# Audio tower: mel features, linear attention, shared expert and routed experts

A Trainium2 kernel in raw Bass, and a series of changes to it. Each change is traced through the code, then its result is given.

Three phases run one after another, each with one hand-written instruction stream per engine, ordered by counting semaphores. The tower phase handles 32 groups of 500 tokens; `skewed` software-pipelines them, so that one step works on several consecutive groups, with many buffers doubled by group parity and eight PSUM banks shared among the stages. Many products are kept near fp32 by splitting each operand into a high and a low float32r part and summing the cross products. The shared phase runs a gated expert over every group while VectorE and TensorE search the router scores for each expert's threshold. The experts phase gathers 2000 tokens for each of 16 experts, in four groups of 500, and applies that expert's weights, which are double-buffered by expert parity.

## The inputs

The reference program's inputs, by name, type and shape:

~~~text
x: float32 [64, 40000]
L0_tok_mel_filters: float32 [40, 51]
L0_tok_dct: float32 [13, 40]
L0_tok_w_proj: float32 [13, 192]
L0_tok_b_proj: float32 [192]
L0_attn_W_qkv: float32 [192, 576]
L0_attn_W_out: float32 [192, 192]
L0_attn_b_out: float32 [192]
L0_ffn_gate_weight: float32 [16, 192]
L0_ffn_Wg: float32 [16, 768, 192]
L0_ffn_Wu: float32 [16, 768, 192]
L0_ffn_Wd: float32 [16, 192, 768]
L0_ffn_Ws_g: float32 [384, 192]
L0_ffn_Ws_u: float32 [384, 192]
L0_ffn_Ws_d: float32 [192, 384]
~~~

## The kernel

This version passes the check below. Parts that the changes do not touch are left out, as marked.

~~~python
from collections import namedtuple
from contextlib import ExitStack
import concourse.bass as bass
from concourse import mybir
F32 = mybir.dt.float32
F32R = mybir.dt.float32r
BF16 = mybir.dt.bfloat16
I32 = mybir.dt.int32
U32 = mybir.dt.uint32
ALU = mybir.AluOpType
ACT = mybir.ActivationFunctionType
BATCH, FRAMES, FRAME = 64, 250, 100
BINS = 2 * (FRAME // 2 + 1)
MEL = 40
D = 192
DA, DB = 128, 64
HEADS, DH = 12, 16
EXPERTS = 16
FE, FS = 768, 384
TOKENS = BATCH * FRAMES
CAP = 2000
P = 125
TILES = TOKENS // P
GT = 4
G = GT * P
GROUPS = TOKENS // G
ROW = D + EXPERTS
CHUNKS = 128 // EXPERTS
CT = TILES // CHUNKS
CLEN = CT * P
EPS_LOG, EPS_LN, EPS_ATT = 1e-6, 1e-5, 1e-6
ROUND = float(3 << 22)
Group = namedtuple("Group", "n half par known")
def wait(eng, sem, per, g, off=0, less=0):
    if g.known and per * (g.n - less) + off <= 0:
        return
    eng.wait_ge(sem, (g.n - less) * per + off)
def apart(eng):
    eng.nop(nofuse=True)
def wait_alone(eng, *which, **how):
    wait(eng, *which, **how)
    apart(eng)
def skewed(eng, step):
    STAGES, FIRST = 5, 6
    def groups(n, half, par, known):
        out = []
        for s in range(STAGES):
            gpar = (par - s) % 2
            gh = half + (par - s - gpar) // 2
            out.append(Group(n - s, gh, gpar, known) if not known or 0 <= n - s < GROUPS else None)
        return out
    for it in range(FIRST):
        step(groups(it, it // 2, it % 2, True))
    with eng.Fori(0, (GROUPS - FIRST) // 2) as i:
        for par in range(2):
            step(groups(i * 2 + (FIRST + par), i + FIRST // 2, par, False))
    for it in range(GROUPS, GROUPS + STAGES - 1):
        step(groups(it, it // 2, it % 2, True))
def tower_phase(nc, io, resident):
    scores_tm, ident = resident["scores_tm"], resident["ident"]
    with ExitStack() as ctx:
        def sb(name, shape, dt=F32):
            return ctx.enter_context(nc.sbuf_tensor(name, shape, dt))
        def sem(name):
            return ctx.enter_context(nc.semaphore(name))
        bank = [ctx.enter_context(nc.psum_tensor(f"bank{i}", [128, 512], F32)) for i in range(8)]
# ... lines 67 to 143 left out
        def _(sp):
            for dst, src in loads:
                sp.dma_start(dst, src).then_inc(consts_in, 16)
            def by_tile(dram, g):
                return dram[bass.ds(g.n * G, G), :].rearrange("(j p) c -> p j c", p=P)
            def step(gs):
                g0, _, _, g3, g4 = gs
                if g0:
                    wait_alone(sp, dft_done, 1, g0, less=1)
                    sp.dma_start(frames[g0.par][:, :], io["framesT"][:, bass.ds(g0.n * G, G)]).then_inc(frames_in[g0.par], 16)
                if g4:
                    wait_alone(sp, x2Ta_ready, 1, g4, 1)
                    wait_alone(sp, x2Tb_ready, 1, g4, 1)
                    sp.dma_start(io["x2T"][0:DA, bass.ds(g4.n * G, G)], x2T_a[g4.par][:, :]).then_inc(xT_out[g4.par], 16)
                    sp.dma_start(io["x2T"][DA:D, bass.ds(g4.n * G, G)], x2T_b[g4.par][:, :]).then_inc(xT_out[g4.par], 16)
                if g3:
                    wait_alone(sp, h1_ready, 1, g3, 1)
                    sp.dma_start(by_tile(io["out"], g3), h1[g3.par][:, :, :]).then_inc(h1_out[g3.par], 16)
                if g4:
                    wait_alone(sp, scores_ready, 1, g4, 1)
                    sp.dma_start(by_tile(io["rows"], g4), row[g4.par][:, :, :]).then_inc(rows_out[g4.par], 16)
            skewed(sp, step)
            for i in range(2):
                sp.wait_ge(rows_out[i], 16 * (GROUPS // 2))
                sp.wait_ge(h1_out[i], 16 * (GROUPS // 2))
                sp.wait_ge(xT_out[i], 32 * (GROUPS // 2))
        @block.gpsimd
        def _(pool):
            pool.wait_ge(consts_in, 16 * len(loads))
            def step(gs):
                g1 = gs[1]
                if g1:
                    wait(pool, h_ready, 1, g1, 1)
                    wait(pool, h1_ready, 1, g1, less=1)
                    nc.gpsimd.tensor_tensor(hb[g1.par][:, :, :], h[g1.par][:, :, :],
                                            b_out[:, :].unsqueeze(1).to_broadcast([P, GT, D]), ALU.add).then_inc(hb_ready, 1)
            skewed(pool, step)
        @block.tensor
        def _(pe):
            pe.wait_ge(consts_in, 16 * len(loads))
            nc.tensor.matmul(bank[0][0:MEL, 0:D], dctT[:, :], wproj[:, :], start=True, stop=True).then_inc(cproj_mm, 1)
            pe.wait_ge(cproj_set, 1)
            pe.wait_ge(low_set, 1)
# ... lines 187 to 196 left out
            def spectrum(g):
                pe.wait_ge(frames_in[g.par], (g.half + 1) * 16)
                wait(pe, h_ready, 1, g)
                nc.tensor.matmul(bank[0][0:BINS, 0:G], dft[:, :], frames[g.par][:, :], start=True, stop=True).then_inc(dft_done, 1)
            def filterbank(g):
                wait(pe, power_ready, 1, g, 1)
                nc.tensor.matmul(bank[1][0:MEL, 0:G], mel[:, :], power[:, :], start=True, stop=True).then_inc(mel_done, 1)
            def project(g):
                wait(pe, logmel_ready, 1, g, 1)
# ... lines 206 to 209 left out
            def queries(g):
                wait(pe, xh_ready, 2, g, 2)
                wait(pe, xl_ready, 2, g, 2)
                for to, c0, m in ((bank[2], 0, DA), (bank[3], DA, DB)):
                    c = slice(c0, c0 + m)
                    for n, (w, x) in enumerate(((wqkv_ah[:, c], xa_h[:, :]), (wqkv_al[:, c], xa_h[:, :]), (wqkv_ah[:, c], xa_l[:, :]),
                                                (wqkv_bh[:, c], xb[:, :]), (wqkv_bl[:, c], xb[0:DB, :]))):
                        last = nc.tensor.matmul(to[0:m, 0:G], w, x, start=(n == 0), stop=(n == 4))
                    last.then_inc(q_done, 1)
            def keys(g):
                for j, to in enumerate((4, 2, 3, 4)):
                    if j == 0:
                        wait(pe, x2Tb_ready, 1, g, 1, less=2)
                    if j in (1, 2):
                        wait(pe, q_ready, 2, g, j)
                    if j == 3:
                        wait(pe, k_ready, 4, g, 1)
                    t = slice(j * P, (j + 1) * P)
                    split_product(bank[to][0:P, 0:2 * D], (
                        (xa_h[:, t], wqkv_ah[:, D:3 * D]), (xa_h[:, t], wqkv_al[:, D:3 * D]), (xa_l[:, t], wqkv_ah[:, D:3 * D]),
                        (xb[:, t], wqkv_bh[:, D:3 * D]), (xb[0:DB, t], wqkv_bl[:, D:3 * D]))).then_inc(kv_done, 1)
            def keys_values(g):
                wait(pe, k_ready, 4, g, 4)
                wait(pe, v_ready, 4, g, 4)
                wait(pe, h1_ready, 1, g)
                for b in range(2):
                    for c, to, m in ((0, bank[5], DA), (DA, bank[6], DB)):
# ... lines 237 to 258 left out
            def router(g):
                wait(pe, x2Ta_ready, 1, g, 1)
                wait(pe, x2Tb_ready, 1, g, 1)
                for j in range(GT):
                    to = bank[7][0:P, j * EXPERTS:(j + 1) * EXPERTS]
                    t = slice(j * P, (j + 1) * P)
                    nc.tensor.matmul(to, x2T_a[g.par][:, t], gate_a[:, :], start=True, stop=False)
                    last = nc.tensor.matmul(to, x2T_b[g.par][:, t], gate_b[:, :], start=False, stop=True)
                last.then_inc(router_done, 1)
            def step(gs):
                _, g1, g2, g3, g4 = gs
                if g1:
                    spectrum(g1)
                if g2:
                    wait(pe, xn_ready, 1, g2, 1)
                    wait(pe, k_ready, 4, g2)
                    transpose(xn, bank[2], bank[3], xT_done)
                if g3:
                    keys_values(g3)
                if g1:
                    filterbank(g1)
                if g2:
                    queries(g2)
                if g3:
                    attend(g3)
                if g1:
                    project(g1)
                if g4:
                    wait(pe, x2_ready, 1, g4, 1)
                    wait(pe, exps_ready, 1, g4)
                    transpose(row[g4.par], bank[7], bank[4], x2T_done)
                if g3:
                    wait(pe, o_ready, 1, g3, 1)
                    transpose(o, bank[5], bank[6], oT_done)
                if g2:
                    keys(g2)
                if g3:
                    out_proj(g3)
                if g4:
                    router(g4)
            skewed(pe, step)
        @block.scalar
        def _(act):
# ... lines 302 to 306 left out
            def inv_std(g, mvx, lnx, rx, mv_sem, ln_sem, r_sem):
                wait(act, mv_sem, 1, g, 1)
                nc.scalar.activation(lnx[:, :], mvx[:, :, 1], ACT.Ln, bias=eps_ln[:, :]).then_inc(ln_sem, 1)
                wait(act, ln_sem, 1, g, 1)
                nc.scalar.activation(rx[:, :], lnx[:, :], ACT.Exp, scale=-0.5).then_inc(r_sem, 1)
            def step(gs):
                _, g1, g2, g3, g4 = gs
                if g1:
                    wait(act, dft_done, 1, g1, 1)
                    wait(act, mel_done, 1, g1)
                    nc.scalar.activation(power[:, :], bank[0][0:BINS, 0:G], ACT.Square).then_inc(power_ready, 1)
                if g2:
                    wait(act, xT_done, 1, g2, 1)
                    wait(act, kv_done, 4, g2)
                    nc.scalar.copy(xa_h[:, :], bank[2][:, 0:G]).then_inc(xh_ready, 1)
                    nc.scalar.copy(xb[0:DB, :], bank[3][0:DB, 0:G]).then_inc(xh_ready, 1)
                if g1:
                    wait(act, mel_done, 1, g1, 1)
                    wait(act, proj_done, 1, g1)
                    nc.scalar.activation(logmel[0:MEL, :], bank[1][0:MEL, 0:G], ACT.Ln, bias=eps_log[:, :]).then_inc(logmel_ready, 1)
                if g2:
                    for n, (e, b, m) in enumerate(((expq_a, bank[2], DA), (expq_b, bank[3], DB))):
                        wait(act, q_done, 2, g2, n + 1)
                        wait(act, q_ready, 2, g2)
                        nc.scalar.activation(e[:, :], b[0:m, 0:G], ACT.Exp).then_inc(expq_ready, 1)
                if g1:
                    wait(act, proj_done, 1, g1, 1)
                    wait(act, hb_ready, 1, g1, less=1)
                    wait(act, xn_ready, 1, g1, less=1)
                    for b in range(2):
                        last = nc.scalar.copy(h[g1.par][:, 2 * b:2 * b + 2, :],
                                              bank[b][0:P, 0:2 * D].rearrange("p (j c) -> p j c", c=D))
                    last.then_inc(h_ready, 1)
                if g4:
                    wait(act, x2T_done, 1, g4, 1)
                    wait(act, router_done, 1, g4, less=1)
                    if not g4.known or g4.n >= 2:
                        act.wait_ge(xT_out[g4.par], g4.half * 32)
                    nc.scalar.copy(x2T_a[g4.par][:, :], bank[7][:, 0:G]).then_inc(x2Ta_ready, 1)
                if g1:
                    inv_std(g1, mv, lnv, rstd, mv_ready, lnv_ready, rstd_ready)
                if g3:
                    wait(act, oT_done, 1, g3, 1)
                    wait(act, wo_done, 1, g3)
                    nc.scalar.copy(oa_h[:, :], bank[5][:, 0:G]).then_inc(oh_ready, 1)
                    nc.scalar.copy(ob[0:DB, :], bank[6][0:DB, 0:G]).then_inc(oh_ready, 1)
                if g2:
                    for j, b in enumerate((4, 2, 3, 4)):
                        wait(act, kv_done, 4, g2, j + 1)
                        wait(act, k_ready, 4, g2)
                        nc.scalar.activation(expk[:, j, :], bank[b][0:P, 0:D], ACT.Exp).then_inc(expk_ready, 1)
                        wait(act, ktv_done, 1, g2, less=1)
                        nc.scalar.copy(v[g2.par][:, j, 0:D], bank[b][0:P, D:2 * D]).then_inc(v_ready, 1)
                if g3:
                    inv_std(g3, mv2, lnv2, rstd2, mv2_ready, lnv2_ready, rstd2_ready)
                if g4:
                    wait(act, router_done, 1, g4, 1)
                    wait(act, sig1_ready, 1, g4)
                    nc.scalar.activation(exps[:, :, :], bank[7][0:P, 0:GT * EXPERTS].rearrange("p (j e) -> p j e", e=EXPERTS),
                                         ACT.Exp, scale=-1.0).then_inc(exps_ready, 1)
            nc.scalar.preload_act_table_set("natural_log_exp_and_others")
            skewed(act, step)
        @block.vector
        def _(dve):
            nc.vector.memset(eps_log[:, :], EPS_LOG).then_inc(consts_set, 1)
            nc.vector.memset(eps_ln[:, :], EPS_LN).then_inc(consts_set, 1)
            nc.vector.memset(logmel[:, :], 1.0).then_inc(consts_set, 1)
# ... lines 374 to 390 left out
            def relu_plus(g, to, src, e, exp_sem, per, off, min_sem, done):
                wait(dve, exp_sem, per, g, off)
                nc.vector.tensor_scalar(e, e, 1.0, None, ALU.min).then_inc(min_sem, 1)
                wait(dve, min_sem, per, g, off)
                nc.vector.scalar_tensor_tensor(out=to, in0=src, scalar=0.0, in1=e, op0=ALU.max, op1=ALU.add).then_inc(done, 1)
            def step(gs):
                _, g1, g2, g3, g4 = gs
                if g2:
                    for n, (to, b, m, hi) in enumerate(((xa_l[:, :], bank[2], DA, xa_h), (xb[DB:128, :], bank[3], DB, xb))):
                        wait(dve, xh_ready, 2, g2, n + 1)
                        nc.vector.tensor_tensor(to, b[0:m, 0:G], hi[0:m, :].bitcast(F32), ALU.subtract).then_inc(xl_ready, 1)
                if g3:
                    wait(dve, ktv_done, 1, g3, 1)
# ... lines 404 to 436 left out
                if g4:
                    wait(dve, x2T_done, 1, g4, 1)
                    wait(dve, router_done, 1, g4, less=1)
                    if not g4.known or g4.n >= 2:
                        dve.wait_ge(xT_out[g4.par], g4.half * 32)
                    apart(dve)
                    nc.vector.tensor_copy(x2T_b[g4.par][:, :], bank[4][0:DB, 0:G]).then_inc(x2Tb_ready, 1)
                if g3:
                    for n, (to, b, m, hi) in enumerate(((oa_l[:, :], bank[5], DA, oa_h), (ob[DB:128, :], bank[6], DB, ob))):
                        wait(dve, oh_ready, 2, g3, n + 1)
                        nc.vector.tensor_tensor(to, b[0:m, 0:G], hi[0:m, :].bitcast(F32), ALU.subtract).then_inc(ol_ready, 1)
                if g1:
                    wait(dve, rstd_ready, 1, g1, 1)
# ... lines 450 to 453 left out
                if g2:
                    for j, b in enumerate((4, 2, 3, 4)):
                        wait(dve, v_ready, 4, g2, j + 1)
                        relu_plus(g2, k[g2.par][:, j, :], bank[b][0:P, 0:D], expk[:, j, :], expk_ready, 4, j + 1, mink_ready, k_ready)
                if g3:
# ... lines 459 to 485 left out
def shared_phase(nc, io, resident):
    scores_tm, ident = resident["scores_tm"], resident["ident"]
    NF = FS // 128
    BITS = 30
    SEARCH, TIES, REST = 2, 2 + BITS // 2, 26
    with ExitStack() as ctx:
        def sb(name, shape, dt=F32):
            return ctx.enter_context(nc.sbuf_tensor(name, shape, dt))
        def sem(name):
            return ctx.enter_context(nc.semaphore(name))
        bank = [ctx.enter_context(nc.psum_tensor(f"sh_bank{i}", [128, 512], F32)) for i in range(8)]
# ... lines 497 to 531 left out
        block = ctx.enter_context(nc.Block())
        def over_groups(eng, step):
            def known(n):
                step(Group(n, n // 2, n % 2, True), SEARCH <= n < TIES)
# ... lines 536 to 546 left out
            known(GROUPS - 1)
        def later(g, by):
            par = (g.par + by) % 2
            if g.known and not 0 <= g.n + by < GROUPS:
                return None
            return Group(g.n + by, g.half + (g.par + by - par) // 2, par, g.known)
        FIRST = Group(0, 0, 0, True)
        LAST = Group(GROUPS - 1, (GROUPS - 1) // 2, (GROUPS - 1) % 2, True)
        def bit_no(g, second):
            return g.n * 2 + (second - 2 * SEARCH)
        def at(g, n):
            return g.known and g.n == n
        @block.sync
        def _(sp):
            for a, b, src in ((raw_ga, raw_gb, io["wsgT"]), (raw_ua, raw_ub, io["wsuT"])):
                sp.dma_start(a[:, :], src[0:DA, :]).then_inc(weights_in, 16)
                sp.dma_start(b[0:DB, :], src[DA:D, :]).then_inc(weights_in, 16)
                sp.dma_start(b[DB:128, :], src[DA:D, :]).then_inc(weights_in, 16)
            sp.dma_start(raw_d[:, :, :], io["wsdT"].rearrange("(c p) n -> p c n", p=128)).then_inc(weights_in, 16)
            def by_tile(g):
                return io["out"][bass.ds(g.n * G, G), :].rearrange("(j p) c -> p j c", p=P)
            def load_x(g):
                wait_alone(sp, xh_ready, 2, g, less=1)
                wait_alone(sp, xal_ready, 1, g, less=1)
                wait_alone(sp, xbl_ready, 1, g, less=1)
                sp.dma_start(x_a[g.par][:, :], io["x2T"][0:DA, bass.ds(g.n * G, G)]).then_inc(x_in[g.par], 16)
                sp.dma_start(x_b[g.par][:, :], io["x2T"][DA:D, bass.ds(g.n * G, G)]).then_inc(x_in[g.par], 16)
            def load_h1(g):
                wait_alone(sp, y_ready, GT, g, less=1)
                sp.dma_start(h1[g.par][:, :, :], by_tile(g)).then_inc(h1_in[g.par], 16)
            def store(g):
                wait_alone(sp, y_ready, GT, g, GT)
                sp.dma_start(by_tile(g), y[g.par][:, :, :]).then_inc(y_out[g.par], 16)
            load_x(FIRST)
            load_h1(FIRST)
            sp.dma_start(same[:, :], io["same_expert"]).then_inc(mats_in, 16)
            sp.dma_start(before[:, :], io["before"]).then_inc(mats_in, 16)
            def step(g, search):
                if later(g, 1):
                    load_x(later(g, 1))
                if later(g, -1):
                    store(later(g, -1))
                if later(g, 1):
                    load_h1(later(g, 1))
            over_groups(sp, step)
            store(LAST)
            for i in range(2):
                sp.wait_ge(y_out[i], 16 * (GROUPS // 2))
        @block.gpsimd
        def _(pool):
            def x_low(g):
                wait(pool, xh_ready, 2, g, 1)
                wait(pool, gu_done, 2 * NF, g, less=1)
                nc.gpsimd.tensor_tensor(xa_l[g.par][:, :], x_a[g.par][:, :], xa_h[g.par][:, :].bitcast(F32), ALU.subtract).then_inc(xal_ready, 1)
            def h_low(g, f):
                wait(pool, hh_ready, NF, g, f + 1)
                nc.gpsimd.tensor_tensor(h_l[g.par][:, f, :], hf[(g.par + f) % 2][:, :], h_h[g.par][:, f, :].bitcast(F32),
                                        ALU.subtract).then_inc(hl_ready, 1)
            x_low(FIRST)
            def step(g, search):
                h_low(g, 0)
                h_low(g, 1)
                if later(g, 1):
                    x_low(later(g, 1))
                h_low(g, 2)
            over_groups(pool, step)
        @block.tensor
        def _(pe):
            def up(g, f):
                if f == 0:
                    wait(pe, xal_ready, 1, g, 1)
                    wait(pe, xbl_ready, 1, g, 1)
                s, cols = g.par, slice(f * 128, (f + 1) * 128)
                for w, (a_h, a_l, b_h, b_l) in enumerate(((ga_h, ga_l, gb_h, gb_l), (ua_h, ua_l, ub_h, ub_l))):
# ... lines 621 to 625 left out
                    nc.tensor.matmul(to, b_h[:, cols], xb[s][:, :], start=False, stop=False)
                    nc.tensor.matmul(to, b_l[:, cols], xb[s][0:DB, :], start=False, stop=True).then_inc(gu_done, 1)
            def down(g):
                wait(pe, hl_ready, NF, g, NF)
                for j in range(GT):
                    wait(pe, y_ready, GT, g, j - 1)
                    cols, to = slice(j * P, (j + 1) * P), bank[4 + j % 2]
                    for f in range(NF):
# ... lines 634 to 653 left out
            def step(g, search):
                up(g, 0)
                if (search and not at(g, SEARCH)) or at(g, TIES):
                    total(bit_no(g, -1))
                if at(g, TIES + 3):
                    pe.wait_ge(chosen_ready, 1)
                    nc.tensor.matmul(bank[7][:, 3:4], before[:, :], slot[:, CLEN - 1:CLEN], start=True, stop=True).then_inc(offsets_done, 1)
                up(g, 1)
                if later(g, -1):
                    down(later(g, -1))
                if search:
                    total(bit_no(g, 0))
                if at(g, 0):
                    pe.wait_ge(by_piece_ready, 1)
                    scores_rows(0)
                if at(g, 1):
                    pe.wait_ge(s_ready, 1)
                    scores_rows(8)
                if at(g, TIES + 1):
                    pe.wait_ge(ties_ready, 1)
                    nc.tensor.matmul(bank[7][:, 1:2], same[:, :], count[:, :], start=True, stop=True)
                    nc.tensor.matmul(bank[7][:, 2:3], before[:, :], ties[:, CLEN - 1:CLEN], start=True, stop=True).then_inc(offsets_done, 1)
                for n, (src, first) in enumerate(((slot_q, 0), (slot_q, 8), (slot_p, 0), (slot_p, 8))):
                    if at(g, TIES + 4 + n):
                        if n == 0:
                            pe.wait_ge(slots_ready, 1)
                        map_back(n, src, first)
                up(g, 2)
# ... lines 682 to 684 left out
        def _(act):
            act.wait_ge(weights_in, 7 * 16)
            for high, src in ((ga_h, raw_ga), (gb_h, raw_gb), (ua_h, raw_ua), (ub_h, raw_ub)):
                nc.scalar.copy(high[:, :], src[:, :])
            nc.scalar.copy(wd[:, :, 0:D], raw_d[:, :, :]).then_inc(high_set, 1)
            def x_high(g):
                act.wait_ge(x_in[g.par], (g.half + 1) * 32)
                wait(act, gu_done, 2 * NF, g, less=1)
                nc.scalar.copy(xa_h[g.par][:, :], x_a[g.par][:, :]).then_inc(xh_ready, 1)
                nc.scalar.copy(xb[g.par][0:DB, :], x_b[g.par][:, :]).then_inc(xh_ready, 1)
            def gate(g, f):
                m = (g.par + f) % 2
                wait(act, gu_done, 2 * NF, g, 2 * f + 1)
                wait(act, hf_ready, NF, g, f - 1)
                nc.scalar.activation(silu[m][:, :], bank[2 * m][:, 0:G], ACT.Silu).then_inc(silu_ready, 1)
            def h_high(g, f):
                wait(act, hf_ready, NF, g, f + 1)
                wait(act, down_done, GT, g, less=1)
                nc.scalar.copy(h_h[g.par][:, f, :], hf[(g.par + f) % 2][:, :]).then_inc(hh_ready, 1)
            x_high(FIRST)
            def step(g, search):
                gate(g, 0)
                gate(g, 1)
                h_high(g, 0)
                h_high(g, 1)
                if later(g, 1):
                    x_high(later(g, 1))
                gate(g, 2)
                h_high(g, 2)
            over_groups(act, step)
        @block.vector
        def _(dve):
            links = [0]
            def then(instruction):
                links[0] += 1
                instruction.then_inc(link, 1)
                dve.wait_ge(link, links[0])
            def x_low(g):
                wait(dve, xh_ready, 2, g, 2)
                wait(dve, gu_done, 2 * NF, g, less=1)
                nc.vector.tensor_tensor(xb[g.par][DB:128, :], x_b[g.par][:, :], xb[g.par][0:DB, :].bitcast(F32), ALU.subtract).then_inc(xbl_ready, 1)
            def product(g, f):
                m = (g.par + f) % 2
                wait(dve, silu_ready, NF, g, f + 1)
                wait(dve, gu_done, 2 * NF, g, 2 * f + 2)
                wait(dve, hl_ready, NF, g, f - 1)
                nc.vector.tensor_tensor(hf[m][:, :], silu[m][:, :], bank[2 * m + 1][:, 0:G], ALU.mult).then_inc(hf_ready, 1)
            def y_sum(g):
# ... lines 733 to 735 left out
                for j in range(GT):
                    wait(dve, down_done, GT, g, j + 1)
                    wait(dve, y_ready, GT, g, j - 1)
                    nc.vector.tensor_tensor(half_y[j % 2][:, :], bank[4 + j % 2][0:P, 0:D], h1[g.par][:, j, :], ALU.add).then_inc(half_ready, 1)
                    wait(dve, half_ready, GT, g, j + 1)
                    nc.vector.tensor_tensor(y[g.par][:, j, :], half_y[j % 2][:, :], bank[4 + j % 2][0:P, D:2 * D], ALU.add).then_inc(y_ready, 1)
            def try_bit(it):
                dve.wait_ge(bit_ready, it + 1)
# ... lines 744 to 774 left out
            dve.wait_ge(high_set, 1)
            for low, src, high, m in ((ga_l, raw_ga, ga_h, 128), (gb_l, raw_gb, gb_h, DB), (ua_l, raw_ua, ua_h, 128), (ub_l, raw_ub, ub_h, DB)):
                nc.vector.tensor_tensor(low[:, :], src[0:m, :], high[0:m, :].bitcast(F32), ALU.subtract)
            nc.vector.tensor_tensor(wd[:, :, D:2 * D], raw_d[:, :, :], wd[:, :, 0:D].bitcast(F32), ALU.subtract).then_inc(low_set, 1)
            x_low(FIRST)
            def step(g, search):
                if (search and not at(g, SEARCH)) or at(g, TIES):
                    settle_bit(bit_no(g, -1))
                if search:
                    try_bit(bit_no(g, 0))
                best = thr[:, :].bitcast(F32)
                if at(g, TIES):
                    dve.wait_ge(thr_ready, BITS)
# ... lines 788 to 795 left out
                    then(nc.vector.tensor_copy(offset[:, :], bank[7][:, 3:4]))
                    then(nc.vector.scalar_tensor_tensor(out=slot[:, :], in0=slot[:, :], scalar=offset[:, :], in1=chosen[:, :],
                                                        op0=ALU.add, op1=ALU.mult))
                if at(g, TIES + 4):
                    nc.vector.scalar_tensor_tensor(out=slot_p[:, :], in0=slot_q[:, :], scalar=float(-P), in1=slot[:, :],
                                                   op0=ALU.mult, op1=ALU.add).then_inc(slots_ready, 1)
                product(g, 0)
                product(g, 1)
                if later(g, -1):
                    y_sum(later(g, -1))
                if search:
                    settle_bit(bit_no(g, 0))
                    try_bit(bit_no(g, 1))
                if at(g, 0):
                    rows_read(0)
                if at(g, 1):
                    rows_read(8)
# ... lines 813 to 836 left out
def experts_phase(nc, io, resident):
    ident = resident["ident"]
    NF = FE // 128
    NG = CAP // G
    OHT = 16
    NCH = TILES // OHT
    AT = {(g, f): c for c, (g, f) in enumerate([(g, f) for g in range(NG - 1) for f in (2, 3, 4)][:NCH])}
    NLOAD, NHIGH = 7, 5
    with ExitStack() as ctx:
        def sb(name, shape, dt=F32):
            return ctx.enter_context(nc.sbuf_tensor(name, shape, dt))
        def sem(name):
            return ctx.enter_context(nc.semaphore(name))
        bank = [ctx.enter_context(nc.psum_tensor(f"ex_bank{i}", [128, 512], F32)) for i in range(8)]
        raw_ga, raw_gb, raw_ua, raw_ub = (sb(n, [128, FE]) for n in ("raw_ga", "raw_gb", "raw_ua", "raw_ub"))
        raw_d = sb("raw_d", [128, NF, D])
        ga_h, ga_l, gb_h, ua_h, ua_l, ub_h = ([sb(f"{n}{i}", [128, FE], F32R) for i in range(2)] for n in (
            "ga_h", "ga_l", "gb_h", "ua_h", "ua_l", "ub_h"))
        gb_l, ub_l = ([sb(f"{n}{i}", [DB, FE], F32R) for i in range(2)] for n in ("gb_l", "ub_l"))
        wd = [sb(f"wd{i}", [128, NF, 2 * D], F32R) for i in range(2)]
        xg = [sb(f"xg{i}", [P, GT, ROW]) for i in range(2)]
        score = [sb(f"score{i}", [P, GT]) for i in range(2)]
        xa_h, xa_l, xb = ([sb(f"{n}{i}", [128, G], F32R) for i in range(2)] for n in ("xa_h", "xa_l", "xb"))
        silu = [sb(f"ex_silu{i}", [128, G]) for i in range(2)]
        hf = [sb(f"hf{i}", [128, G]) for i in range(2)]
# ... lines 862 to 882 left out
        block = ctx.enter_context(nc.Block())
        def over_experts(eng, step):
            def known(n):
                for g in range(NG):
# ... lines 887 to 894 left out
            known(EXPERTS - 1)
        def later(e, by):
            par = (e.par + by) % 2
            if e.known and e.n + by >= EXPERTS:
                return None
            return Group(e.n + by, e.half + (e.par + by - par) // 2, par, e.known)
        def following(e, g):
            return (e, g + 1) if g + 1 < NG else (later(e, 1), 0)
# ... lines 903 to 906 left out
        FIRST = Group(0, 0, 0, True)
        LAST = Group(EXPERTS - 1, (EXPERTS - 1) // 2, (EXPERTS - 1) % 2, True)
        @block.sync
        def _(sp):
            sp.dma_start(iota_f[:, :], io["iotas"]).then_inc(iota_in, 16)
            def load(e):
                wait_alone(sp, split_ready, 1, e)
                gate, up = io["wgT"][bass.ds(e.n * D, D), :], io["wuT"][bass.ds(e.n * D, D), :]
                for src, a, b in ((gate, raw_ga, raw_gb), (up, raw_ua, raw_ub)):
                    sp.dma_start(a[:, :], src[0:DA, :]).then_inc(weights_in, 16)
                    sp.dma_start(b[0:DB, :], src[DA:D, :]).then_inc(weights_in, 16)
                    sp.dma_start(b[DB:128, :], src[DA:D, :]).then_inc(weights_in, 16)
                sp.dma_start(raw_d[:, :, :], io["wdT"][bass.ds(e.n * FE, FE), :].rearrange("(c p) n -> p c n", p=128)).then_inc(weights_in, 16)
            load(FIRST)
            def step(e, g):
                if g == 0 and later(e, 1):
                    load(later(e, 1))
            over_experts(sp, step)
        @block.gpsimd
        def _(pool):
            def split_low(e, part):
                p = e.par
                wait(pool, high_ready, NHIGH, e, (2, NHIGH)[part])
                if part == 0:
                    for dst, src, hi in ((ga_l, raw_ga, ga_h), (ua_l, raw_ua, ua_h)):
                        nc.gpsimd.tensor_tensor(dst[p][:, :], src[:, :], hi[p][:, :].bitcast(F32), ALU.subtract)
                else:
                    for dst, src, hi in ((gb_l, raw_gb, gb_h), (ub_l, raw_ub, ub_h)):
                        nc.gpsimd.tensor_tensor(dst[p][:, :], src[0:DB, :], hi[p][0:DB, :].bitcast(F32), ALU.subtract)
                    nc.gpsimd.tensor_tensor(wd[p][:, :, D:2 * D], raw_d[:, :, :], wd[p][:, :, 0:D].bitcast(F32),
                                            ALU.subtract).then_inc(split_ready, 1)
            def gather(e, g):
                wait(pool, index_ready, 1, e, 1)
                wait(pool, tr_done, 2 * NG, e, 2 * (g - 1))
                wait(pool, score_ready, NG, e, g - 1)
                apart(pool)
                for j in range(GT):
                    n = g * GT + j
                    nc.gpsimd.indirect_dma_start(
                        out=xg[g % 2][:, j, :], out_offset=None, in_=io["rows"],
                        in_offset=bass.IndirectOffsetOnAxis(ap=index[e.par][:, n:n + 1], axis=0)).then_inc(gathered[g % 2], 16)
            def scatter(e, g):
                if g == 0:
# ... lines 950 to 961 left out
            def step(e, g):
                ne, ng = following(e, g)
                if ne:
                    gather(ne, ng)
                after = later(e, 1)
                if after and g in (1, 2):
                    split_low(after, g - 1)
                pe_, pg = preceding(e, g)
                if pe_:
                    scatter(pe_, pg)
# ... lines 972 to 976 left out
        def _(pe):
# ... lines 978 to 987 left out
            def transpose(e, g, part):
                if part == 0:
                    wait(pe, gathered[g % 2], 16 * GT * NG // 2, e, 16 * GT * (g // 2 + 1))
                    wait(pe, xbl_ready, NG, e, g)
                else:
                    wait(pe, xal_ready, NG, e, g + 1)
                apart(pe)
                c0, m = ((0, DA), (DA, DB))[part]
# ... lines 996 to 998 left out
            def up(e, g, f):
                if f == 0:
                    wait(pe, split_ready, 1, e, 1)
                    wait(pe, xal_ready, NG, e, g + 1)
                    wait(pe, xbl_ready, NG, e, g + 1)
                p, s, cols = e.par, g % 2, slice(f * 128, (f + 1) * 128)
                for w, (a_h, a_l, b_h, b_l) in enumerate(((ga_h, ga_l, gb_h, gb_l), (ua_h, ua_l, ub_h, ub_l))):
                    wait(pe, (silu_ready, hf_ready)[w], NG * NF, e, NF * g + f - 1)
                    to = bank[2 * (f % 2) + w][:, 0:G]
                    nc.tensor.matmul(to, a_h[p][:, cols], xa_h[s][:, :], start=True, stop=False)
                    nc.tensor.matmul(to, a_l[p][:, cols], xa_h[s][:, :], start=False, stop=False)
                    nc.tensor.matmul(to, a_h[p][:, cols], xa_l[s][:, :], start=False, stop=False)
                    nc.tensor.matmul(to, b_h[p][:, cols], xb[s][:, :], start=False, stop=False)
                    nc.tensor.matmul(to, b_l[p][:, cols], xb[s][0:DB, :], start=False, stop=True).then_inc(gu_done, 1)
            def down(e, g):
                wait(pe, hl_ready, NG * NF, e, NF * (g + 1))
                for j in range(GT):
                    wait(pe, yo_ready, NG * GT, e, GT * g + j - 1)
                    cols = slice(j * P, (j + 1) * P)
                    to = bank[4 + j % 2]
# ... lines 1019 to 1027 left out
            def step(e, g):
                ne, ng = following(e, g)
                after = later(e, 1)
                for f in range(NF):
                    up(e, g, f)
                    if f == 1:
                        pe_, pg = preceding(e, g)
                        if pe_:
                            down(pe_, pg)
                    if f == 2 and ne:
                        transpose(ne, ng, 0)
                    if f == 4 and ne:
                        transpose(ne, ng, 1)
                    if after and (g, f - 1) in AT:
                        list_tokens(after, AT[g, f - 1])
# ... lines 1043 to 1045 left out
        def _(act):
            def x_high(e, g, part):
                wait(act, tr_done, 2 * NG, e, 2 * g + part + 1)
                wait(act, gu_done, 2 * NF * NG, e, 2 * NF * (g - 1))
                if part == 0:
                    nc.scalar.copy(xa_h[g % 2][:, :], bank[6][:, 0:G]).then_inc(xah_ready, 1)
                else:
                    nc.scalar.copy(xb[g % 2][0:DB, :], bank[6][0:DB, 0:G]).then_inc(xbh_ready, 1)
            def gate(e, g, f):
                wait(act, gu_done, 2 * NF * NG, e, 2 * (NF * g + f) + 1)
                wait(act, hf_ready, NF * NG, e, NF * g + f - 1)
                nc.scalar.activation(silu[f % 2][:, :], bank[2 * (f % 2)][:, 0:G], ACT.Silu).then_inc(silu_ready, 1)
# ... lines 1058 to 1067 left out
            def split_high(e, n):
                if n == 0:
                    wait(act, weights_in, 16 * NLOAD, e, 16 * NLOAD)
                    wait(act, down_done, NG * GT, e, less=1)
                if n < 4:
                    high, raw = ((ga_h, raw_ga), (ua_h, raw_ua), (gb_h, raw_gb), (ub_h, raw_ub))[n]
# ... lines 1074 to 1081 left out
            def step(e, g):
                ne, ng = following(e, g)
                gate(e, g, 0)
                gate(e, g, 1)
                h_high(e, g, 0)
                h_high(e, g, 1)
                pe_, pg = preceding(e, g)
                if pe_:
                    y_low(pe_, pg)
                for f in range(2, NF):
                    gate(e, g, f)
                    h_high(e, g, f)
                    if f in (2, 4) and ne:
                        x_high(ne, ng, f // 2 - 1)
                    if later(e, 1) and f > 2 and 3 * g + f - 3 < NHIGH:
                        split_high(later(e, 1), 3 * g + f - 3)
# ... lines 1098 to 1134 left out
            def product(e, g, f):
                wait(dve, silu_ready, NF * NG, e, NF * g + f + 1)
                wait(dve, gu_done, 2 * NF * NG, e, 2 * (NF * g + f) + 2)
                wait(dve, hl_ready, NF * NG, e, NF * g + f - 1)
                nc.vector.tensor_tensor(hf[f % 2][:, :], silu[f % 2][:, :], bank[2 * (f % 2) + 1][:, 0:G], ALU.mult).then_inc(hf_ready, 1)
# ... lines 1140 to 1161 left out
            def step(e, g):
                ne, ng = following(e, g)
                after = later(e, 1)
                product(e, g, 0)
                product(e, g, 1)
                h_low(e, g, 0)
                h_low(e, g, 1)
                pe_, pg = preceding(e, g)
                if pe_:
                    y_sum(pe_, pg)
                for f in range(2, NF):
                    product(e, g, f)
                    if after and (g, f) in AT:
                        list_lhs(after, AT[g, f])
                    h_low(e, g, f)
                    if f == 2 and ne:
                        scores(ne, ng)
                    if f in (2, 4) and ne:
                        x_low(ne, ng, f // 2 - 1)
                if g == NG - 2 and after:
                    list_end(after)
                if g == NG - 1 and later(e, 2):
                    list_rhs_of(later(e, 2))
            over_experts(dve, step)
            y_sum(LAST, NG - 1)
def audio_tower(nc, io):
    with ExitStack() as ctx:
        resident = {
            "ident": ctx.enter_context(nc.sbuf_tensor("ident", [128, 128], F32)),
            "slot_p": ctx.enter_context(nc.sbuf_tensor("slot_p", [P, EXPERTS, TILES], BF16)),
            "slot_q": ctx.enter_context(nc.sbuf_tensor("slot_q", [P, EXPERTS, TILES], BF16)),
        }
        with nc.sbuf_tensor("scores_tm", [P, TILES, EXPERTS], F32) as scores_tm:
# ... lines 1195 to 1197 left out
_IO = ["framesT", "dft", "mel", "dct", "w_proj", "b_proj", "wqkv", "wout", "b_out", "gateT", "wsgT", "wsuT", "wsdT",
       "wgT", "wuT", "wdT", "ident", "same_head", "head_of", "same_expert", "before", "iotas"]
def _constants():
# ... lines 1201 to 1206 left out
    iotas = np.concatenate([np.tile(np.arange(1, P + 1), (P, 1)), np.arange(P)[:, None],
                            np.tile(np.arange(EXPERTS), (P, 1)), np.tile(np.arange(TILES), (P, 1))], axis=1)
# ... lines 1209 to 1240 left out
def kernel(**inputs):
# ... lines 1242 to 1247 left out
    for name in _IO:
        a = np.ascontiguousarray(laid[name])
        arrays[f"in_{name}"] = a
        io[name] = nc.dram_tensor(f"in_{name}", a.shape, mybir.dt.from_np(a.dtype), kind="ExternalInput").ap()
    io["x2T"] = nc.dram_tensor("x2T", (D, TOKENS), F32, kind="Internal").ap()
    io["rows"] = nc.dram_tensor("rows", (TOKENS, ROW), F32, kind="Internal").ap()
    io["out"] = nc.dram_tensor("out", (TOKENS, D), F32, kind="ExternalOutput").ap()
# ... lines 1255 to 1258 left out
~~~

## The check

Each version is built for the chip and then run in the instruction-level simulator with its race detector on. The run must end, and the outputs must be finite and agree with the reference within bounds. A version can fail by a data race (a PSUM bank conflict among them), a semaphore race, a deadlock, NaN or inf, wrong values, a read of memory that it has not written, or a refusal by the build. The simulator fills memory that was never written with NaN and refuses most reads of bytes that still belong to an earlier tile.

## Change 1, to the kernel above

~~~diff
--- before.py
+++ after.py
@@ -41,7 +41,7 @@
     wait(eng, *which, **how)
     apart(eng)
 def skewed(eng, step):
-    STAGES, FIRST = 5, 6
+    STAGES, FIRST = 4, 6
     def groups(n, half, par, known):
         out = []
         for s in range(STAGES):
@@ -147,10 +147,10 @@
             def by_tile(dram, g):
                 return dram[bass.ds(g.n * G, G), :].rearrange("(j p) c -> p j c", p=P)
             def step(gs):
-                g0, _, _, g3, g4 = gs
-                if g0:
-                    wait_alone(sp, dft_done, 1, g0, less=1)
-                    sp.dma_start(frames[g0.par][:, :], io["framesT"][:, bass.ds(g0.n * G, G)]).then_inc(frames_in[g0.par], 16)
+                g1, g2, g3, g4 = gs
+                if g1:
+                    wait_alone(sp, dft_done, 1, g1, less=1)
+                    sp.dma_start(frames[g1.par][:, :], io["framesT"][:, bass.ds(g1.n * G, G)]).then_inc(frames_in[g1.par], 16)
                 if g4:
                     wait_alone(sp, x2Ta_ready, 1, g4, 1)
                     wait_alone(sp, x2Tb_ready, 1, g4, 1)
@@ -171,7 +171,7 @@
         def _(pool):
             pool.wait_ge(consts_in, 16 * len(loads))
             def step(gs):
-                g1 = gs[1]
+                g1 = gs[0]
                 if g1:
                     wait(pool, h_ready, 1, g1, 1)
                     wait(pool, h1_ready, 1, g1, less=1)
@@ -219,7 +219,7 @@
             def keys(g):
                 for j, to in enumerate((4, 2, 3, 4)):
                     if j == 0:
-                        wait(pe, x2Tb_ready, 1, g, 1, less=2)
+                        wait(pe, x2Tb_ready, 1, g, less=2)
                     if j in (1, 2):
                         wait(pe, q_ready, 2, g, j)
                     if j == 3:
@@ -266,7 +266,7 @@
                     last = nc.tensor.matmul(to, x2T_b[g.par][:, t], gate_b[:, :], start=False, stop=True)
                 last.then_inc(router_done, 1)
             def step(gs):
-                _, g1, g2, g3, g4 = gs
+                g1, g2, g3, g4 = gs
                 if g1:
                     spectrum(g1)
                 if g2:
@@ -310,7 +310,7 @@
                 wait(act, ln_sem, 1, g, 1)
                 nc.scalar.activation(rx[:, :], lnx[:, :], ACT.Exp, scale=-0.5).then_inc(r_sem, 1)
             def step(gs):
-                _, g1, g2, g3, g4 = gs
+                g1, g2, g3, g4 = gs
                 if g1:
                     wait(act, dft_done, 1, g1, 1)
                     wait(act, mel_done, 1, g1)
@@ -364,7 +364,6 @@
                     wait(act, sig1_ready, 1, g4)
                     nc.scalar.activation(exps[:, :, :], bank[7][0:P, 0:GT * EXPERTS].rearrange("p (j e) -> p j e", e=EXPERTS),
                                          ACT.Exp, scale=-1.0).then_inc(exps_ready, 1)
-            nc.scalar.preload_act_table_set("natural_log_exp_and_others")
             skewed(act, step)
         @block.vector
         def _(dve):
@@ -394,7 +393,7 @@
                 wait(dve, min_sem, per, g, off)
                 nc.vector.scalar_tensor_tensor(out=to, in0=src, scalar=0.0, in1=e, op0=ALU.max, op1=ALU.add).then_inc(done, 1)
             def step(gs):
-                _, g1, g2, g3, g4 = gs
+                g1, g2, g3, g4 = gs
                 if g2:
                     for n, (to, b, m, hi) in enumerate(((xa_l[:, :], bank[2], DA, xa_h), (xb[DB:128, :], bank[3], DB, xb))):
                         wait(dve, xh_ready, 2, g2, n + 1)
~~~

The change drops the stage of `skewed` that loads `frames` one step ahead, removes the activation-table preload, and lowers the `x2Tb_ready` count awaited in `keys` by one. Two things are to be checked: whether `bank[4]` has been read by the `x2T_b` copy before `keys` overwrites it, and whether each `frames` buffer is refilled only after its last `dft` matmul and before its next.

In every step that has both, `g4.n` equals `g2.n - 2`. PE runs `transpose(row[g4.par], bank[7], bank[4], x2T_done)` and later `keys(g2)`, whose `j == 0` product writes `bank[4][0:P, 0:2 * D]`. Between the two, DVE has to copy `bank[4][0:DB, 0:G]` into `x2T_b`; for group `g2.n - 2` that copy brings `x2Tb_ready` to `g2.n - 1`.

The edited wait asks for only `g2.n - 2`, the copy of the step before. At `g2.n == 2` the count is 0 and `wait` emits nothing. The `o_ready` wait does not help: the DVE line straight after the copy already needs the transposed `o`, so `o_ready` rises ahead of the copy. The copy itself waits for `x2T_done`, not for `keys`. PE's write to partitions 0-124 and DVE's read of 0-63 in one bank are therefore unordered and may coincide, which the Trainium skill's PSUM page calls a collision.

The `frames` load of group n waits for `dft_done` n - 1, which covers group n - 2, the buffer's last reader. `spectrum` waits for `(g.half + 1) * 16`. That place holds.

Verdict: it fails with a data race.

Result: the version failed with a data race.

~~~text
PsumBankConflict: PSUM bank conflict (core 0): DVE READ(bank4) and the earlier PE WRITE(bank4) both use PSUM bank 4, partitions 0-31, and nothing orders them: the earlier instruction is PE instruction #199 and engine DVE is only synchronized with PE instructions through #187. Two engines may not access one 2048-byte PSUM bank within the same 32-partition quadrant at the same time, reads included and whether or not their bytes overlap (here partitions 0-124 on PE and 0-63 on DVE): the bank is one single-ported RAM per partition and the hardware does not arbitrate. On trn2 the NEFF runs to completion and NRT reports TRAINIUM_NC_ERROR_TYPE_PSUM_COLLISION (NRT_EXEC_COMPLETED_WITH_ERR, code 1004), a colliding read can return corrupted data and a colliding Activation or DVE write is mostly dropped; measured for every pairing of a PE write, an Activation read or write and a DVE read or write in one block, clean across quadrants and across banks. Order the two with a semaphore wait, or put them on different banks. (neuron-cc's scheduler fences such pairs, in a pass concourse does not run; Tile serializes the accesses to each PSUM bank.)
[cut]
~~~

## Change 2, to the kernel above

~~~diff
--- before.py
+++ after.py
@@ -41,7 +41,7 @@
     wait(eng, *which, **how)
     apart(eng)
 def skewed(eng, step):
-    STAGES, FIRST = 5, 6
+    STAGES, FIRST = 4, 6
     def groups(n, half, par, known):
         out = []
         for s in range(STAGES):
@@ -147,10 +147,10 @@
             def by_tile(dram, g):
                 return dram[bass.ds(g.n * G, G), :].rearrange("(j p) c -> p j c", p=P)
             def step(gs):
-                g0, _, _, g3, g4 = gs
-                if g0:
-                    wait_alone(sp, dft_done, 1, g0, less=1)
-                    sp.dma_start(frames[g0.par][:, :], io["framesT"][:, bass.ds(g0.n * G, G)]).then_inc(frames_in[g0.par], 16)
+                g1, g2, g3, g4 = gs
+                if g1:
+                    wait_alone(sp, dft_done, 1, g1, less=1)
+                    sp.dma_start(frames[g1.par][:, :], io["framesT"][:, bass.ds(g1.n * G, G)]).then_inc(frames_in[g1.par], 16)
                 if g4:
                     wait_alone(sp, x2Ta_ready, 1, g4, 1)
                     wait_alone(sp, x2Tb_ready, 1, g4, 1)
@@ -171,7 +171,7 @@
         def _(pool):
             pool.wait_ge(consts_in, 16 * len(loads))
             def step(gs):
-                g1 = gs[1]
+                g1 = gs[0]
                 if g1:
                     wait(pool, h_ready, 1, g1, 1)
                     wait(pool, h1_ready, 1, g1, less=1)
@@ -266,7 +266,7 @@
                     last = nc.tensor.matmul(to, x2T_b[g.par][:, t], gate_b[:, :], start=False, stop=True)
                 last.then_inc(router_done, 1)
             def step(gs):
-                _, g1, g2, g3, g4 = gs
+                g1, g2, g3, g4 = gs
                 if g1:
                     spectrum(g1)
                 if g2:
@@ -310,7 +310,7 @@
                 wait(act, ln_sem, 1, g, 1)
                 nc.scalar.activation(rx[:, :], lnx[:, :], ACT.Exp, scale=-0.5).then_inc(r_sem, 1)
             def step(gs):
-                _, g1, g2, g3, g4 = gs
+                g1, g2, g3, g4 = gs
                 if g1:
                     wait(act, dft_done, 1, g1, 1)
                     wait(act, mel_done, 1, g1)
@@ -364,7 +364,6 @@
                     wait(act, sig1_ready, 1, g4)
                     nc.scalar.activation(exps[:, :, :], bank[7][0:P, 0:GT * EXPERTS].rearrange("p (j e) -> p j e", e=EXPERTS),
                                          ACT.Exp, scale=-1.0).then_inc(exps_ready, 1)
-            nc.scalar.preload_act_table_set("natural_log_exp_and_others")
             skewed(act, step)
         @block.vector
         def _(dve):
@@ -394,7 +393,7 @@
                 wait(dve, min_sem, per, g, off)
                 nc.vector.scalar_tensor_tensor(out=to, in0=src, scalar=0.0, in1=e, op0=ALU.max, op1=ALU.add).then_inc(done, 1)
             def step(gs):
-                _, g1, g2, g3, g4 = gs
+                g1, g2, g3, g4 = gs
                 if g2:
                     for n, (to, b, m, hi) in enumerate(((xa_l[:, :], bank[2], DA, xa_h), (xb[DB:128, :], bank[3], DB, xb))):
                         wait(dve, xh_ready, 2, g2, n + 1)
@@ -778,6 +777,7 @@
             nc.vector.tensor_tensor(wd[:, :, D:2 * D], raw_d[:, :, :], wd[:, :, 0:D].bitcast(F32), ALU.subtract).then_inc(low_set, 1)
             x_low(FIRST)
             def step(g, search):
+                product(g, 0)
                 if (search and not at(g, SEARCH)) or at(g, TIES):
                     settle_bit(bit_no(g, -1))
                 if search:
@@ -799,10 +799,11 @@
                 if at(g, TIES + 4):
                     nc.vector.scalar_tensor_tensor(out=slot_p[:, :], in0=slot_q[:, :], scalar=float(-P), in1=slot[:, :],
                                                    op0=ALU.mult, op1=ALU.add).then_inc(slots_ready, 1)
-                product(g, 0)
                 product(g, 1)
                 if later(g, -1):
                     y_sum(later(g, -1))
+                if later(g, 1):
+                    x_low(later(g, 1))
                 if search:
                     settle_bit(bit_no(g, 0))
                     try_bit(bit_no(g, 1))
~~~

The change loads `frames` in the step that uses them, drops the activation-table preload, and in the shared phase moves `product(g, 0)` to the step's start and inserts an `x_low` call after `y_sum`. Two things are to be checked: whether everything `product(g, 0)` waits on is raised without the search work now behind it, and whether `xbl_ready` rises exactly once per group.

`product(g, 0)` waits for `silu_ready` 3n + 1, `gu_done` 6n + 2 and `hl_ready` 3n - 1. The first comes from ACT's `gate(g, 0)`, the second from `up(g, 0)`, the third from Pool's `h_low` of group n - 1. On PE `up(g, 0)` stands ahead of `total(bit_no(g, -1))`, and the earlier `total` calls need bits that DVE tried in earlier steps. The search work now behind the product raises none of the three counts, so this place holds.

`up(g, 0)` waits for `xbl_ready` n + 1. Only DVE's `x_low` raises it, and the kernel above finishes all 32 groups, so its DVE stream already runs `x_low` once for each group. The diff adds a call and removes none.

In step 0 group 1 is therefore done twice. Both instructions wait for `xh_ready` 4, with no `gu_done` wait, and write `xb[1][DB:128, :]`. No DVE wait in that step follows from the first one's `xbl_ready`, so the two writes are unordered. The surplus count would also release `up(2, 0)` early, two steps later.

Verdict: it fails with a data race.

Result: the version failed with a data race.

~~~text
RaceCondition: Single-core race (core 0)
WRITE(sh_xb1) without proper synchronization with prior op WRITE(sh_xb1) which is DVE instruction #1976, but this WRITE is only synchronized with DVE instructions through #1975.
Prior Instruction I-5662 : DVE TensorTensor wait:S[sh_xh_ready]>=4 out=[dt.float32r@sh_xb1_set+32000:[[500, 64], [1, 500]]] in=[dt.float32@sh_x_b1_set:[[500, 64], [1, 500]], dt.float32@sh_xb1_set:[[500, 64], [1, 500]]] op=AluOpType.subtract  update:S[sh_xbl_ready]++1
Current Instruction I-5672 : DVE TensorTensor wait:S[sh_xh_ready]>=4 out=[dt.float32r@sh_xb1_set+32000:[[500, 64], [1, 500]]] in=[dt.float32@sh_x_b1_set:[[500, 64], [1, 500]], dt.float32@sh_xb1_set:[[500, 64], [1, 500]]] op=AluOpType.subtract  update:S[sh_xbl_ready]++1
~~~

## Change 3, to the kernel above

~~~diff
--- before.py
+++ after.py
@@ -41,7 +41,7 @@
     wait(eng, *which, **how)
     apart(eng)
 def skewed(eng, step):
-    STAGES, FIRST = 5, 6
+    STAGES, FIRST = 4, 6
     def groups(n, half, par, known):
         out = []
         for s in range(STAGES):
@@ -147,10 +147,10 @@
             def by_tile(dram, g):
                 return dram[bass.ds(g.n * G, G), :].rearrange("(j p) c -> p j c", p=P)
             def step(gs):
-                g0, _, _, g3, g4 = gs
-                if g0:
-                    wait_alone(sp, dft_done, 1, g0, less=1)
-                    sp.dma_start(frames[g0.par][:, :], io["framesT"][:, bass.ds(g0.n * G, G)]).then_inc(frames_in[g0.par], 16)
+                g1, g2, g3, g4 = gs
+                if g1:
+                    wait_alone(sp, dft_done, 1, g1, less=1)
+                    sp.dma_start(frames[g1.par][:, :], io["framesT"][:, bass.ds(g1.n * G, G)]).then_inc(frames_in[g1.par], 16)
                 if g4:
                     wait_alone(sp, x2Ta_ready, 1, g4, 1)
                     wait_alone(sp, x2Tb_ready, 1, g4, 1)
@@ -171,7 +171,7 @@
         def _(pool):
             pool.wait_ge(consts_in, 16 * len(loads))
             def step(gs):
-                g1 = gs[1]
+                g1 = gs[0]
                 if g1:
                     wait(pool, h_ready, 1, g1, 1)
                     wait(pool, h1_ready, 1, g1, less=1)
@@ -266,7 +266,7 @@
                     last = nc.tensor.matmul(to, x2T_b[g.par][:, t], gate_b[:, :], start=False, stop=True)
                 last.then_inc(router_done, 1)
             def step(gs):
-                _, g1, g2, g3, g4 = gs
+                g1, g2, g3, g4 = gs
                 if g1:
                     spectrum(g1)
                 if g2:
@@ -310,7 +310,7 @@
                 wait(act, ln_sem, 1, g, 1)
                 nc.scalar.activation(rx[:, :], lnx[:, :], ACT.Exp, scale=-0.5).then_inc(r_sem, 1)
             def step(gs):
-                _, g1, g2, g3, g4 = gs
+                g1, g2, g3, g4 = gs
                 if g1:
                     wait(act, dft_done, 1, g1, 1)
                     wait(act, mel_done, 1, g1)
@@ -364,7 +364,6 @@
                     wait(act, sig1_ready, 1, g4)
                     nc.scalar.activation(exps[:, :, :], bank[7][0:P, 0:GT * EXPERTS].rearrange("p (j e) -> p j e", e=EXPERTS),
                                          ACT.Exp, scale=-1.0).then_inc(exps_ready, 1)
-            nc.scalar.preload_act_table_set("natural_log_exp_and_others")
             skewed(act, step)
         @block.vector
         def _(dve):
@@ -394,7 +393,7 @@
                 wait(dve, min_sem, per, g, off)
                 nc.vector.scalar_tensor_tensor(out=to, in0=src, scalar=0.0, in1=e, op0=ALU.max, op1=ALU.add).then_inc(done, 1)
             def step(gs):
-                _, g1, g2, g3, g4 = gs
+                g1, g2, g3, g4 = gs
                 if g2:
                     for n, (to, b, m, hi) in enumerate(((xa_l[:, :], bank[2], DA, xa_h), (xb[DB:128, :], bank[3], DB, xb))):
                         wait(dve, xh_ready, 2, g2, n + 1)
~~~

The change cuts `skewed` from five stages to four, so `frames` are loaded in the same step as `spectrum`, and removes the explicit activation-table preload. Two things are to be checked: whether a table set holding each function is active before the first activation that needs it, and whether every `frames` load waits for the buffer's previous `dft` matmul without closing a cycle of waits.

The tower's ACT stream uses `ACT.Square`, `ACT.Ln`, `ACT.Exp` and copies. The Trainium skill's ScalarE page states that a pass of the compiler back end puts a table load before every activation that needs one. The shared phase already relies on this: its ACT stream calls `ACT.Silu` and has no preload. Without the explicit line, the first activation still finds its set loaded.

`frames` has two buffers. The load of group n waits for `dft_done` n - 1, so the matmul of group n - 2, the last reader of `frames[g1.par]`, has completed. `spectrum` then waits for `frames_in[g.par]` to reach `(g.half + 1) * 16`, and one load at a time is in flight on that semaphore.

On the sync queue, load n + 1 stands behind step n's stores, which wait for `x2Ta_ready`, `x2Tb_ready` and `scores_ready` of group n - 3 and `h1_ready` of group n - 2. No engine's step uses a group other than `g1` to `g4`, so step n needs no group above n, and `spectrum(n + 1)` opens PE's next step. No wait leads back to load n + 1.

Verdict: it passes the check.

Result: the version passed the check.

## Change 4, to the kernel above

~~~diff
--- before.py
+++ after.py
@@ -850,9 +850,8 @@
         bank = [ctx.enter_context(nc.psum_tensor(f"ex_bank{i}", [128, 512], F32)) for i in range(8)]
         raw_ga, raw_gb, raw_ua, raw_ub = (sb(n, [128, FE]) for n in ("raw_ga", "raw_gb", "raw_ua", "raw_ub"))
         raw_d = sb("raw_d", [128, NF, D])
-        ga_h, ga_l, gb_h, ua_h, ua_l, ub_h = ([sb(f"{n}{i}", [128, FE], F32R) for i in range(2)] for n in (
-            "ga_h", "ga_l", "gb_h", "ua_h", "ua_l", "ub_h"))
-        gb_l, ub_l = ([sb(f"{n}{i}", [DB, FE], F32R) for i in range(2)] for n in ("gb_l", "ub_l"))
+        ga_h, ga_l, gb_h, gb_l, ua_h, ua_l, ub_h, ub_l = ([sb(f"{n}{i}", [128, FE], F32R) for i in range(2)] for n in (
+            "ga_h", "ga_l", "gb_h", "gb_l", "ua_h", "ua_l", "ub_h", "ub_l"))
         wd = [sb(f"wd{i}", [128, NF, 2 * D], F32R) for i in range(2)]
         xg = [sb(f"xg{i}", [P, GT, ROW]) for i in range(2)]
         score = [sb(f"score{i}", [P, GT]) for i in range(2)]
@@ -932,7 +931,7 @@
                         nc.gpsimd.tensor_tensor(dst[p][:, :], src[:, :], hi[p][:, :].bitcast(F32), ALU.subtract)
                 else:
                     for dst, src, hi in ((gb_l, raw_gb, gb_h), (ub_l, raw_ub, ub_h)):
-                        nc.gpsimd.tensor_tensor(dst[p][:, :], src[0:DB, :], hi[p][0:DB, :].bitcast(F32), ALU.subtract)
+                        nc.gpsimd.tensor_tensor(dst[p][:, :], src[:, :], hi[p][:, :].bitcast(F32), ALU.subtract)
                     nc.gpsimd.tensor_tensor(wd[p][:, :, D:2 * D], raw_d[:, :, :], wd[p][:, :, 0:D].bitcast(F32),
                                             ALU.subtract).then_inc(split_ready, 1)
             def gather(e, g):
@@ -1009,7 +1008,7 @@
                     nc.tensor.matmul(to, a_l[p][:, cols], xa_h[s][:, :], start=False, stop=False)
                     nc.tensor.matmul(to, a_h[p][:, cols], xa_l[s][:, :], start=False, stop=False)
                     nc.tensor.matmul(to, b_h[p][:, cols], xb[s][:, :], start=False, stop=False)
-                    nc.tensor.matmul(to, b_l[p][:, cols], xb[s][0:DB, :], start=False, stop=True).then_inc(gu_done, 1)
+                    nc.tensor.matmul(to, b_l[p][:, cols], xb[s][:, :], start=False, stop=True).then_inc(gu_done, 1)
             def down(e, g):
                 wait(pe, hl_ready, NG * NF, e, NF * (g + 1))
                 for j in range(GT):
~~~

The change widens `gb_l` and `ub_l` from `DB` to 128 partitions, computes all their rows in `split_low`, and contracts them with the whole of `xb`. Two things are to be checked: whether rows `DB:128` of `raw_gb`, `raw_ub`, `gb_h` and `ub_h` are written before `split_low` reads them, and whether the product of those new rows with `xb[DB:128]` belongs in the sum.

`load` fills `b[0:DB, :]` and `b[DB:128, :]` of `raw_gb` and `raw_ub` with the same `src[DA:D, :]`, so all 128 rows are written by the seven DMAs. `split_high` waits for the `16 * NLOAD` counts of its expert before its first copy. Part 1 of `split_low` waits for `high_ready` 5e + 5, behind the `gb_h` and `ub_h` copies. All rows of those two are already operands of the `b_h[p][:, cols]` matmul, so they are defined. The next `load` waits for `split_ready`, raised by the last Pool subtraction, which covers all eight cores. The overwritten `gb_l[p]` last served expert e - 2, whose `down_done` total `split_high` awaits.

`xb` holds the high part of x in rows `0:DB` and the low part in `DB:128`. Both halves of `gb_l` hold the same weight remainder, since both halves of `raw_gb` are equal. The widened matmul therefore adds low weight times low x, the fourth product of (high + low)(high + low). Both operands now contract over 128 rows, and `up` already waits for `xbl_ready`, which covers the lower half of `xb`.

Verdict: it passes the check.

Result: the version passed the check.

## Change 5, on top of change 3

~~~diff
--- before.py
+++ after.py
@@ -37,9 +37,6 @@
     eng.wait_ge(sem, (g.n - less) * per + off)
 def apart(eng):
     eng.nop(nofuse=True)
-def wait_alone(eng, *which, **how):
-    wait(eng, *which, **how)
-    apart(eng)
 def skewed(eng, step):
     STAGES, FIRST = 4, 6
     def groups(n, half, par, known):
@@ -149,18 +146,18 @@
             def step(gs):
                 g1, g2, g3, g4 = gs
                 if g1:
-                    wait_alone(sp, dft_done, 1, g1, less=1)
+                    wait(sp, dft_done, 1, g1, less=1)
                     sp.dma_start(frames[g1.par][:, :], io["framesT"][:, bass.ds(g1.n * G, G)]).then_inc(frames_in[g1.par], 16)
                 if g4:
-                    wait_alone(sp, x2Ta_ready, 1, g4, 1)
-                    wait_alone(sp, x2Tb_ready, 1, g4, 1)
+                    wait(sp, x2Ta_ready, 1, g4, 1)
+                    wait(sp, x2Tb_ready, 1, g4, 1)
                     sp.dma_start(io["x2T"][0:DA, bass.ds(g4.n * G, G)], x2T_a[g4.par][:, :]).then_inc(xT_out[g4.par], 16)
                     sp.dma_start(io["x2T"][DA:D, bass.ds(g4.n * G, G)], x2T_b[g4.par][:, :]).then_inc(xT_out[g4.par], 16)
                 if g3:
-                    wait_alone(sp, h1_ready, 1, g3, 1)
+                    wait(sp, h1_ready, 1, g3, 1)
                     sp.dma_start(by_tile(io["out"], g3), h1[g3.par][:, :, :]).then_inc(h1_out[g3.par], 16)
                 if g4:
-                    wait_alone(sp, scores_ready, 1, g4, 1)
+                    wait(sp, scores_ready, 1, g4, 1)
                     sp.dma_start(by_tile(io["rows"], g4), row[g4.par][:, :, :]).then_inc(rows_out[g4.par], 16)
             skewed(sp, step)
             for i in range(2):
@@ -565,16 +562,16 @@
             def by_tile(g):
                 return io["out"][bass.ds(g.n * G, G), :].rearrange("(j p) c -> p j c", p=P)
             def load_x(g):
-                wait_alone(sp, xh_ready, 2, g, less=1)
-                wait_alone(sp, xal_ready, 1, g, less=1)
-                wait_alone(sp, xbl_ready, 1, g, less=1)
+                wait(sp, xh_ready, 2, g, less=1)
+                wait(sp, xal_ready, 1, g, less=1)
+                wait(sp, xbl_ready, 1, g, less=1)
                 sp.dma_start(x_a[g.par][:, :], io["x2T"][0:DA, bass.ds(g.n * G, G)]).then_inc(x_in[g.par], 16)
                 sp.dma_start(x_b[g.par][:, :], io["x2T"][DA:D, bass.ds(g.n * G, G)]).then_inc(x_in[g.par], 16)
             def load_h1(g):
-                wait_alone(sp, y_ready, GT, g, less=1)
+                wait(sp, y_ready, GT, g, less=1)
                 sp.dma_start(h1[g.par][:, :, :], by_tile(g)).then_inc(h1_in[g.par], 16)
             def store(g):
-                wait_alone(sp, y_ready, GT, g, GT)
+                wait(sp, y_ready, GT, g, GT)
                 sp.dma_start(by_tile(g), y[g.par][:, :, :]).then_inc(y_out[g.par], 16)
             load_x(FIRST)
             load_h1(FIRST)
@@ -909,7 +906,7 @@
         def _(sp):
             sp.dma_start(iota_f[:, :], io["iotas"]).then_inc(iota_in, 16)
             def load(e):
-                wait_alone(sp, split_ready, 1, e)
+                wait(sp, split_ready, 1, e)
                 gate, up = io["wgT"][bass.ds(e.n * D, D), :], io["wuT"][bass.ds(e.n * D, D), :]
                 for src, a, b in ((gate, raw_ga, raw_gb), (up, raw_ua, raw_ub)):
                     sp.dma_start(a[:, :], src[0:DA, :]).then_inc(weights_in, 16)
~~~

The change deletes `wait_alone` and calls plain `wait` in its place on the sync queue, so no `nop` stands between a wait and what follows it. Two things are to be checked: whether no caller of `wait_alone` remains in any phase, and whether each `dma_start` in `step`, `load_x`, `load_h1`, `store` and `load` is still held by every wait before it, including those with register counts.

The version it starts from has eleven printed calls of `wait_alone`: five in the tower's `step`, three in `load_x`, one each in `load_h1`, `store` and the experts' `load`. All pass `sp`, and the sync blocks of all three phases are printed whole. The diff turns each of the eleven into `wait` with the same arguments. `apart`, which `gather`, PE's `transpose` and DVE still call, stays defined.

The removed `nop` raised no semaphore and waited for none. `wait` still emits `eng.wait_ge(sem, (g.n - less) * per + off)` in front of the DMA, with the same register expression in the rolled loop. The Trainium skill's DMA page says that any semaphore wait happens on the issuing sequencer before dispatch, so the sequencer passes every wait before it issues the transfer, and a second DMA stands behind the first.

The counts are unchanged. `load_x` of group n needs `xh_ready` 2(n - 1) and `xal_ready` and `xbl_ready` n - 1, which frees the buffers of group n - 2; `store` needs `y_ready` 4n + 4; `load` of expert e needs `split_ready` e.

Verdict: it passes the check.

Result: the version passed the check.
